# A change to a kernel

A Trainium2 kernel in Tile. Each change is traced through the code before it is run; then its result is given, and at the end why.

## The reference

~~~python
import numpy as np
import jax
import jax.numpy as jnp
def _softmax(x, axis=-1):
    return jax.nn.softmax(x, axis=axis)
def _gelu(x):
    return jax.nn.gelu(x, approximate=True)
def _silu(x):
    return jax.nn.silu(x)
def _sigmoid(x):
    return jax.nn.sigmoid(x)
def _layernorm(x, axis=-1, eps=1e-05):
    m = jnp.mean(x, axis=axis, keepdims=True)
    v = jnp.var(x, axis=axis, keepdims=True)
    return (x - m) / jnp.sqrt(v + eps)
def _scatter_add(tgt, idx, src, axis=0):
    return tgt.at[idx].add(src)
def _segment_sum(src, seg, n):
    return jax.ops.segment_sum(src, seg, n)
kernel_name = 'mk_gnn_resnorm_d1_gnn_r8_658456'
def setup_inputs(seed: int=0):
    np.random.seed(seed)
    _w = jnp.asarray
    def _rec_inputs():
        import jax
        import jax.numpy as jnp
        _gk = jax.random.key(seed)
        x = -0.0005121 + 1.001 * jax.random.normal(jax.random.fold_in(_gk, 1), (12500, 64), jnp.float32)
        src = jax.random.randint(jax.random.fold_in(_gk, 2), (400000,), 0, 12500, jnp.int32)
        dst = jnp.minimum((12500 * jax.random.uniform(jax.random.fold_in(_gk, 3), (400000,)) ** 2.0).astype(jnp.int32), 99999)
        _o = jnp.argsort(dst, stable=True)
        src = src[_o]
        dst = dst[_o]
        edge_attr_64 = -9.77346e-05 + 0.999888 * jax.random.normal(jax.random.fold_in(_gk, 12), (400000, 64), jnp.float32)
        return (x, src, dst, edge_attr_64)
    x, src, dst, edge_attr_64 = _rec_inputs()
    def _L0_gnn_setup():
        import jax, jax.numpy as jnp
        import numpy as np
        N_NODES = 6250
        N_EDGES = 100000
        NDIM_IN = 64
        EDIM = 64
        NDIM_OUT = 64
        key = jax.random.key(seed)
        ks = jax.random.split(key, 8)
        def xav(k, shape):
            fan_in, fan_out = (shape[0], shape[-1])
            std = np.sqrt(2.0) * np.sqrt(2.0 / (fan_in + fan_out))
            return jax.random.normal(k, shape, dtype=jnp.float32) * std
        return {'nfeats': jax.random.normal(ks[0], (N_NODES, NDIM_IN), dtype=jnp.float32), 'efeats': jax.random.normal(ks[1], (N_EDGES, EDIM), dtype=jnp.float32), 'W_ne': xav(ks[2], (NDIM_IN + EDIM, NDIM_OUT)), 'W_attn': xav(ks[3], (2 * NDIM_IN + EDIM, 1)), 'b_attn': jnp.zeros((1,), dtype=jnp.float32), 'W_out': xav(ks[4], (NDIM_IN + NDIM_OUT, NDIM_OUT)), 'src': jax.random.randint(ks[5], (N_EDGES,), 0, N_NODES, dtype=jnp.int64 if jax.config.jax_enable_x64 else jnp.int32), 'dst': jax.random.randint(ks[6], (N_EDGES,), 0, N_NODES, dtype=jnp.int64 if jax.config.jax_enable_x64 else jnp.int32)}
    _L0_gnn_all = _L0_gnn_setup()
    _L0_gnn_in = {k: v for k, v in _L0_gnn_all.items() if k in ('W_ne', 'W_attn', 'b_attn', 'W_out')}
    del _L0_gnn_all
    return {'x': x, 'src': src, 'dst': dst, 'edge_attr_64': edge_attr_64, 'L0_gnn_W_ne': _L0_gnn_in['W_ne'], 'L0_gnn_W_attn': _L0_gnn_in['W_attn'], 'L0_gnn_b_attn': _L0_gnn_in['b_attn'], 'L0_gnn_W_out': _L0_gnn_in['W_out']}
def reference(x, src, dst, edge_attr_64, L0_gnn_W_ne, L0_gnn_W_attn, L0_gnn_b_attn, L0_gnn_W_out):
    import jax
    import jax.numpy as jnp
    def _L0_gnn_ref(nfeats, efeats, W_ne, W_attn, b_attn, W_out, src, dst):
        import jax, jax.numpy as jnp
        import numpy as np
        N_NODES = 6250
        N_EDGES = 100000
        NDIM_IN = 64
        EDIM = 64
        NDIM_OUT = 64
        N = nfeats.shape[0]
        h_src = nfeats[src]
        h_dst = nfeats[dst]
        z_att = jnp.concatenate([h_src, h_dst, efeats], axis=-1)
        e = jax.nn.leaky_relu(z_att @ W_attn + b_attn, negative_slope=0.01)[:, 0]
        m = jnp.concatenate([h_src, efeats], axis=-1) @ W_ne
        emax = jax.ops.segment_max(e, dst, num_segments=N)
        ex = jnp.exp(e - emax[dst])
        denom = jax.ops.segment_sum(ex, dst, num_segments=N)
        alpha = ex / denom[dst]
        z = jax.ops.segment_sum(alpha[:, None] * m, dst, num_segments=N)
        out = jax.nn.relu(jnp.concatenate([nfeats, z], axis=-1) @ W_out)
        return out
    x = _layernorm(x + _L0_gnn_ref(x, edge_attr_64, L0_gnn_W_ne, L0_gnn_W_attn, L0_gnn_b_attn, L0_gnn_W_out, src, dst), axis=-1)
    return x
_drawn_inputs = setup_inputs
def setup_inputs(seed=0):
    import zlib
    import numpy as np
    out = dict(_drawn_inputs(seed))
    spreads = {}
    factors = {}
    for name, (base, spread) in spreads.items():
        noise = np.random.default_rng([zlib.crc32(name.encode()), seed]).standard_normal(out[name].shape)
        drawn = base * np.exp(spread * noise) if base else spread * noise
        out[name] = jnp.asarray(drawn.astype(out[name].dtype))
    for name, factor in factors.items():
        out[name] = (out[name] * factor).astype(out[name].dtype)
    return out
~~~

## The kernel

This version passes the check below. Parts that the changes do not touch are left out, as marked.

~~~python
from contextlib import ExitStack, nullcontext
import concourse.bass as bass
import concourse.tile as tile
from concourse import mybir
from concourse.bass import ds
from concourse.masks import make_identity
from concourse._compat import with_exitstack
F32 = mybir.dt.float32
I32 = mybir.dt.int32
AF = mybir.ActivationFunctionType
OP = mybir.AluOpType
AX = mybir.AxisListType
P = 128
T = 4
GE = P * T
# ... lines 16 to 21 left out
S = 48
BG = 32
BIG = 6
LOWS = 6
SG = 4
BS = 16
DO = BS + 1
# ... lines 29 to 40 stand in the diff
NOD = NODS[-1][1]
DBL = 2
HB = 4
RING = 2048
# ... lines 45 to 52 left out
def sorted_path(ctx, tc, x, dst, idx, edge, w_ne, w_attn, b_attn, w_out, out, flag):
    nc = tc.nc
    N, D = x.shape
    E = edge.shape[0]
    NB = (N + P - 1) // P
    NFULL = N // P
    TAIL = N - NFULL * P
    NG = idx.shape[0]
    REST = E - (NG - 1) * GE
    RP = REST // T
    assert REST == P and NG % BG
    within = "a destination is a node"
    const = ctx.enter_context(tc.tile_pool(name="const", bufs=1))
    dram = ctx.enter_context(tc.tile_pool(name="dram", bufs=1, space=bass.MemoryType.DRAM))
# ... lines 67 to 74 left out
    DG = sum(ROUNDS)
    BD = max(ROUNDS)
    assert DO + BD <= BG
    begins = [sum(ROUNDS[:d]) for d in range(DB + 1)]
    left = NG - DG - sum(sizes)
    while left > 0:
        sizes.insert(0, min(left, BS))
        left -= sizes[0]
    starts = [DG + sum(sizes[:k]) for k in range(len(sizes))]
    def width(g):
        q = min(1.0, (g + 1) / NG)
        return min(S, int(42 * q + 7) // 4 * 4)
    widths = [width(b0 + G) for b0, G in zip(starts, sizes)]
    NK = len(sizes)
    chunk_sizes = [n for n, many in CHUNKS for _ in range(many)]
    chunk_ends = {sum(chunk_sizes[:c + 1]): n for c, n in enumerate(chunk_sizes)}
    assert HC * ND == P and HC * D <= 512 and sum(chunk_sizes) == DG == NODS[-1][0]
    def nodes_of(g):
        return next(n for upto, n in NODS if g < upto)
    def each_of(g):
        return next(n for upto, n in EACHS if g < upto)
# ... lines 96 to 100 left out
    edges_ = sorted({*begins, *(upto for upto, _ in NODS), *(upto for upto, _ in EACHS)})
    spans = list(zip(edges_, edges_[1:]))
# ... lines 103 to 117 left out
    wins = [dram.tile([P, S], F32, name=f"wins{k}") for k in range((NG + P - 1) // P)]
# ... lines 119 to 133 left out
    places = const.tile([P, NB * NOD], I16, name="places")
    nc.gpsimd.iota(places, pattern=[[1, NB * NOD]], base=0, channel_multiplier=0,
                   allow_small_or_imprecise_dtypes=True)
    s_src = const.tile([P, NB], F32, name="s_src")
    low, place = (const.tile([P, T, DG], F32, name=n) for n in ("low", "place"))
    high, slot_ = (const.tile([P, T, DG], BF16, name=n) for n in ("high", "slot_"))
# ... lines 140 to 150 left out
    counts = const.tile([P, NB, ND], F32, name="counts")
# ... lines 152 to 159 left out
    feats = loop.enter_context(tc.tile_pool(name="feats", bufs=ZB))
    tiny = loop.enter_context(tc.tile_pool(name="tiny", bufs=2))
    psum = loop.enter_context(tc.tile_pool(name="psum", bufs=2, space=bass.MemoryType.PSUM))
    def cut(bank, *widths):
        at, out_ = 0, []
        for w in widths:
            out_.append(bank[:, at:at + w])
            at += w
        assert at <= 512
        return out_
    fixed = psum.tile([P, 512], F32, name="fixed", bufs=1)
    slots, w_edge, alpha, win, ysum, scrap = cut(fixed, S, D, T * BG, SG * S, SG * T, 8)
    w_edge = w_edge.unsqueeze(1)
    alpha0 = alpha
    alpha = alpha.rearrange("p (t g) -> p t g", t=T)
    win = win.rearrange("p (g s) -> p g s", g=SG)
    ysum = ysum.rearrange("p (g t) -> p g t", g=SG)
    soft = psum.tile([P, 512], F32, name="soft", bufs=1)
# ... lines 178 to 189 stand in the diff
        for a, b in zip(begins, begins[1:]):
            nc.sync.dma_start(out=srcs[:, a:b], in_=idx[a:b].rearrange("g p c -> p g c"))
        return srcs
    def dense_limits():
        fit = pre.tile([P, 2, DG], F32, name="fit", bufs=1)
        at = 0
        for upto, n in NODS:
            nc.gpsimd.memset(fit[:, 0, at:upto], 1.0 - n)
            nc.gpsimd.memset(fit[:, 1, at:upto], -float(min(FIT, n)))
# ... lines 199 to 205 stand in the diff
        nc.scalar.activation(ends_, srcs[:, :, T:2 * T].rearrange("p g t -> p t g"), AF.Copy)
        nc.vector.tensor_scalar(parted[0], ids_, 7, None, op0=OP.logical_shift_right)
        nc.scalar.activation(high, parted[0], AF.Copy)
        nc.vector.tensor_scalar(parted[1], ids_, P - 1, None, op0=OP.bitwise_and)
        nc.scalar.activation(low, parted[1], AF.Copy)
        def wide(a):
            return a.unsqueeze(1).to_broadcast([P, T, DG])
        nc.vector.tensor_tensor(slot_, ends_, wide(d0b[:, 0:DG]), op=OP.subtract)
        nc.vector.tensor_tensor(ends_, slot_, wide(fit[:, 0]), op=OP.add)
        nc.vector.tensor_reduce(fars[:, NK:NK + 1], ends_, axis=AX.XY, op=OP.max)
        nc.vector.tensor_tensor(place, high, wide(fit[:, 1]), op=OP.mult)
        nc.vector.tensor_tensor(place, place, slot_, op=OP.subtract)
# ... lines 218 to 225 stand in the diff
        srcs = chunks.tile([P, BS, 2 * T], I32, name="srcs", bufs=3)
        last = g0 + G == NG
        if last:
            nc.vector.memset(srcs, 0)
            nc.sync.dma_start(out=srcs[0:RP, G - 1], in_=idx[NG - 1, P - RP:P])
        for a in range(0, G - last, SG if k == 0 else G):
            b = min(a + (SG if k == 0 else G), G - last)
            nc.sync.dma_start(out=srcs[:, a:b], in_=idx[g0 + a:g0 + b].rearrange("g p c -> p g c"))
        return srcs
    def as_floats(k, srcs):
        G = sizes[k]
        nc.scalar.activation(pp[:, :, 0:G], srcs[:, 0:G, T:2 * T].rearrange("p g t -> p t g"), AF.Copy)
    def slots_of(k):
        g0, G = starts[k], sizes[k]
        drel = chunks.tile([P, T, BG], F32, name="drel", bufs=3)
        nc.vector.tensor_tensor(drel[:, :, 0:G], pp[:, :, 0:G],
                                d0b[:, g0:g0 + G].unsqueeze(1).to_broadcast([P, T, G]), op=OP.subtract)
# ... lines 243 to 248 left out
    def in_turn(loads):
        ahead_ = None
        for load in loads:
            if ahead_ is not None:
                tc.add_manual_dep(load.ins, ahead_.name,
                                  mybir.DependencyInfo(mybir.DependencyClass.Sync, mybir.DependencyReason.DATA),
# ... lines 255 to 261 stand in the diff
                                      "(g p t) f -> p g (t f)", p=P, t=T))
                for a in range(0, whole, HALF))
        if whole < n:
            nc.sync.dma_start(out=ze[0:RP, n - 1],
                              in_=edge[E - REST:E, :].rearrange("(p t) f -> p t f", t=T))
        return ze
    issued = []
    def gather(g0, n, srcs, b0, plain):
        zx = feats.tile([P, SG, T, EW + D], F32, name="zx")
        for g in range(n):
            for t in range(T):
                r = RP if g0 + g == NG - 1 else P
                at = srcs[0:r, g0 + g - b0, t:t + 1]
                issued.append(nc.gpsimd.indirect_dma_start(
                    out=zx[0:r, g, t, 1:EW] if plain else zx[0:r, g, t, 0:EW], out_offset=None,
                    in_=x[:, :] if plain else table[:, :],
                    in_offset=bass.IndirectOffsetOnAxis(ap=at, axis=0)).ins)
# ... lines 279 to 284 left out
    def ahead_of(g0, n, b0):
        Sk = widths[starts.index(b0)]
        ze = early.pop(g0) if g0 in early else edges(g0, n)
        wrow = tiny.tile([P, SG, S], F32, name="wrow")[:, :, 0:Sk]
        for k in range(g0 // P, (g0 + n - 1) // P + 1):
            a, b1 = max(g0, k * P), min(g0 + n, (k + 1) * P)
            by = nc.sync if b0 > DG else nc.scalar
            by.dma_start(out=wrow[:, a - g0:b1 - g0, :],
                              in_=wins[k][a - k * P:b1 - k * P, 0:Sk].unsqueeze(0).to_broadcast([P, b1 - a, Sk]))
        fetched[g0] = ze, wrow
    def rows_of(g0, n):
        assert g0 + n < NG or n == 1
        return RP if g0 + n == NG else P
    def scores(g0, n, zx, drel, b0, plain):
# ... lines 299 to 301 left out
        ze, wrow = fetched.pop(g0)
        nc.scalar.activation(win[0:r, 0:n, 0:Sk], wrow[0:r, 0:n, :], AF.Copy)
        nc.scalar.activation(zx[0:r, 0:n, :, EW:EW + D], ze[0:r, 0:n], AF.Copy)
# ... lines 305 to 318 left out
        at = pr[:, :, :, 0:Sk]
# ... lines 320 to 325 left out
    def dense_edges(g0, n, name, by_group):
# ... lines 327 to 334 left out
        else:
            def one(g):
                at = (to[:, g // 2 * 2 * T:(g // 2 * 2 + 2) * T].rearrange("p (t g) f -> p t g f", g=2)[:, :, g % 2, :]
# ... lines 338 to 355 left out
        nc.scalar.activation(flat_, row, AF.Square, bias=p_col)
# ... lines 357 to 365 left out
    def look_rows(g0, n, loads):
        ed, wrow = loads
        many = nodes_of(g0)
        assert many == nodes_of(g0 + n - 1)
        pr = feats.tile([P, SG, T, D], F32, name="pr", bufs=1)
        total = tiny.tile([P, 2, EACH, T], F32, name="total")[:, :, 0:n]
        nc.vector.tensor_tensor(pr[:, 0:n], ed[:, 0:n], w_edge.unsqueeze(1).to_broadcast([P, n, T, D]), op=OP.mult)
        nc.vector.tensor_reduce(total[:, 0], pr[:, 0:n], axis=AX.X, op=OP.add)
        at = pr[:, 0].rearrange("p t f -> p (t f)")[:, 0:n * T * many].rearrange("p (g t n) -> p g t n", g=n, n=many)
        nc.vector.tensor_tensor(at, slots[:, 0:many].unsqueeze(1).unsqueeze(1).to_broadcast([P, n, T, many]),
                                slot_[:, :, g0:g0 + n].rearrange("p t g -> p g t").unsqueeze(3).to_broadcast([P, n, T, many]),
                                op=OP.is_equal)
        nc.vector.tensor_tensor(at, at, wrow[:, 0:n].unsqueeze(2).to_broadcast([P, n, T, many]), op=OP.mult)
        nc.vector.tensor_reduce(total[:, 1], at, axis=AX.X, op=OP.add)
        y0 = kept_at(g0)
        nc.vector.tensor_tensor(y_dense[:, :, y0:y0 + n].rearrange("p t g -> p g t"), total[:, 0], total[:, 1], op=OP.add)
    def look_scores(g, found):
        pr = feats.tile([P, SG, T, D], F32, name="pr", bufs=1)
        hits = pr.rearrange("p g t f -> p (g t f)")[:, 0:T * NB].rearrange("p (t h) -> p t h", t=T)
        nc.vector.tensor_tensor(hits, count_[:, 0:NB].unsqueeze(1).to_broadcast([P, T, NB]),
                                high[:, :, g:g + 1].to_broadcast([P, T, NB]), op=OP.is_equal)
# ... lines 387 to 391 left out
    def dense_counts(g):
        highs, lows = [], []
        wide = NB * min(FIT, nodes_of(g))
        for t in range(T):
            hi = big().rearrange("l p t -> l (p t)")[:, 0:wide]
            nc.scalar.activation(hi, places[:, 0:wide], AF.Square, bias=place[:, t, g:g + 1])
            nc.scalar.activation(hi, hi, AF.Relu, scale=-1.0, bias=1.0)
            lows.append(work.tile([P, P], F32, name="lows", bufs=LOWS))
            nc.vector.tensor_scalar(lows[t], count_, low[:, t, g:g + 1], kept[:, t, kept_at(g):kept_at(g) + 1],
                                    op0=OP.is_equal, op1=OP.mult)
            highs.append(hi)
# ... lines 403 to 415 stand in the diff
            rel[0:1, g:g + 1], engines=(EngineType.DVE,), min_val=0, max_val=ND - nodes_of(g),
            skip_runtime_bounds_check_because=within)
# ... lines 418 to 426 stand in the diff
            skip_runtime_bounds_check_because=within)
        at = counts[:, :, ds(vs[0], 1)]
        nc.vector.tensor_scalar(at, at, fac, None, op0=OP.mult)
    def dense_weights(g0, n):
        many = nodes_of(g0)
        w = tiny.tile([P, T * EACH * NOD], F32, name="wd", bufs=1)[:, 0:T * EACH * many]
        w = w.rearrange("p (t g n) -> p t g n", t=T, n=many)
        for j in range(n):
            nc.vector.tensor_tensor(w[:, :, j], slots[:, 0:many].unsqueeze(1).to_broadcast([P, T, many]),
                                    slot_[:, :, g0 + j:g0 + j + 1].to_broadcast([P, T, many]), op=OP.is_equal)
# ... lines 437 to 439 left out
    def node_of(g):
        _, vs = nc.values_load_multi_w_load_instructions(
            dn[0:1, g:g + 1], engines=(EngineType.DVE,), min_val=0, max_val=DN - 1,
            skip_runtime_bounds_check_because=within)
        return vs[0]
    def edge_products(g0, n, ep, w, bank_):
        many = nodes_of(g0)
        z = bank_[:, T * NB:T * NB + (n + n % 2) * many].rearrange("p (g n) -> p g n", n=many)
        flat_ = ep.rearrange("p a f -> p (a f)")
        for h in range(0, n, 2):
            of = flat_[:, h * T * D:min(h + 2, EACH) * T * D]
# ... lines 451 to 454 left out
            for i, (rows_, cols) in enumerate(steps):
                nc.tensor.matmul(z[:, h:h + 2], rows_, cols, start=(i == 0), stop=(i + 1 == len(steps)), skip_group_check=True)
        return g0, n, z
    def edge_sum(g0, n, z):
        for c in range(n + n % 2):
            of = slice(c % 2 * D, (c % 2 + 1) * D)
            at = acce[of, ds(node_of(g0 + min(c, n - 1)), nodes_of(g0))]
            nc.vector.tensor_tensor(at, at, z[of, c, :], op=OP.add)
    def node_products(g0):
        pairs = psum.tile([P, SG, P], F32, name="pg", bufs=4).rearrange("p a b -> p (a b)")
        for h0 in range(0, NB, HC):
            m = min(HC, NB - h0)
            nc.tensor.matmul(pairs[0:m * ND, 0:m * D], counts[:, h0:h0 + m, :].rearrange("l h n -> l (h n)"),
                             xall[:, h0:h0 + m, 1:EW], start=(h0 == 0), stop=(h0 + m == NB), skip_group_check=True)
# ... lines 469 to 483 left out
    def node_sum(g0, z):
        at = accd[0:D, ds(node_of(g0), ND)]
        nc.vector.tensor_tensor(at, at, z, op=OP.add)
# ... lines 487 to 498 left out
    def neighbours(k, d=None):
        g0, G = starts[k], sizes[k]
# ... lines 501 to 506 left out
        for to, g0, n in rows_:
            for h in range(HQ):
# ... lines 509 to 513 left out
                if n > r0:
                    at = dst[(g0 + r0) * GE + h * P - 1:(g0 + r0) * GE + h * P]
# ... lines 516 to 528 left out
        nc.scalar.activation(same, step, AF.Relu, bias=1.0)
# ... lines 530 to 533 left out
        nc.scalar.activation(mask, pen, AF.Relu, bias=1.0)
# ... lines 535 to 687 left out
    def add_in(g0, n, pg, b0, fac):
        Sk = widths[starts.index(b0)]
        _, vs = nc.values_load_multi_w_load_instructions(
# ... lines 691 to 699 left out
    before = ExitStack()
# ... lines 701 to 733 left out
    nc.sync.dma_start(out=meet, in_=dst[DG * GE - 1:DG * GE + 1].unsqueeze(0))
    sd = pre.tile([P, NB], F32, name="sd", bufs=1)
    NW = len(wins)
    d0p = pre.tile([P, NW], I32, name="d0p", bufs=1)
    wks = [counts.rearrange("p h n -> p (h n)")[:, k * S:(k + 1) * S] for k in range(NW)]
    nc.scalar.activation(w_dst, attn[:, D:2 * D], AF.Copy)
    nc.scalar.activation(w_src, attn[:, 0:D], AF.Copy)
# ... lines 741 to 743 left out
    with before:
        def window(k):
            nc.gpsimd.indirect_dma_start(
                out=wks[k], out_offset=None, in_=sdflat.rearrange("(r s) -> r s", s=S),
                in_offset=bass.IndirectOffsetOnAxis(ap=d0p[:, k:k + 1], axis=1))
        def dots(c0, c1, by, to):
            prod = pre.tile([P, 2 * CB, D], F32, name="prod")
            n = c1 - c0
            nc.vector.tensor_tensor(prod[:, :n, :], xall[:, c0:c1, 1:EW],
                                    by.unsqueeze(1).to_broadcast([P, n, D]), op=OP.mult)
# ... lines 754 to 758 left out
        nc.scalar.dma_start(out=sdflat[NB * P:SD].unsqueeze(0), in_=zero)
        nc.sync.dma_start(out=d0p[:, 0:NW - 1], in_=dst[0:(NW - 1) * P * GE].rearrange("(k p e) -> p k e", p=P, e=GE)[:, :, 0])
        nc.sync.dma_start(out=d0p[0:NG - (NW - 1) * P, NW - 1:NW],
                          in_=dst[(NW - 1) * P * GE:E].rearrange("(e o) -> e o", o=1)[0:E - (NW - 1) * P * GE:GE, :])
        with tc.manual_schedule(engines={EngineType.DVE, EngineType.Pool, EngineType.Activation, EngineType.PE, EngineType.SP}):
            lots0 = [(g0, SG) for g0 in range(DG, DG + sizes[0], SG)]
            ahead = [gather(g0, n, lists[0], DG, True) for g0, n in lots0[:2]]
            for c0 in range(0, NB, CB):
                dots(c0, min(c0 + CB, NB), w_dst, sd[:, c0:min(c0 + CB, NB)])
            nc.vector.tensor_scalar(sd, sd, b_col, None, op0=OP.add)
            psd = psum.tile([P, SG, P], F32, name="pg", bufs=4)[0:NB, 0, :]
            nc.tensor.transpose(psd, sd, ident)
            sdt = pre.tile([NB, P], F32, name="sdt", bufs=1)
            nc.vector.tensor_copy(sdt, psd)
            nc.scalar.dma_start(out=sdflat[0:NB * P].rearrange("(b p) -> b p", p=P), in_=sdt)
            neighbours(0)
            for g0, n in lots0[:3]:
                early[g0] = edges(g0, n)
            for c0 in range(0, NB, 2 * CB):
                c1 = min(c0 + 2 * CB, NB)
                dots(c0, c1, w_src, xall[:, c0:c1, 0])
                nc.sync.dma_start(
                    out=table[c0 * P:c1 * P, :].rearrange("(b p) f -> p b f", p=P),
                    in_=xall[:, c0:c1, :])
            pwt = psum.tile([P, SG, P], F32, name="pg", bufs=4)
# ... lines 784 to 793 left out
            for g0 in range(0, NG, 3 * P):
                n = min(3 * P, NG - g0)
                pb = psum.tile([P, SG, P], F32, name="pg", bufs=4).rearrange("p k n -> p (k n)")
                nc.tensor.matmul(pb[:, :n], ones_row, d0f[:, g0:g0 + n], start=True, stop=True)
                nc.scalar.activation(d0b[:, g0:g0 + n], pb[:, :n], AF.Copy)
            nc.vector.tensor_scalar(dn, d0f[:, 0:DG + 1], float(DN - 1), None, op0=OP.min)
            relf = pre.tile([1, DG], F32, name="relf", bufs=1)
            at = 0
            for n, many in CHUNKS:
                chunked = [a.rearrange("o (c g) -> o c g", g=n) for a in (relf[:, at:at + n * many], d0f[:, at:at + n * many])]
                nc.vector.tensor_tensor(chunked[0], chunked[1], chunked[1][:, :, 0:1].to_broadcast([1, many, n]), op=OP.subtract)
                at += n * many
            room = pre.tile([1, DG], F32, name="room", bufs=1)
            for a, b in spans:
                nc.vector.memset(room[:, a:b], float(ND - nodes_of(a)))
            over_ = pre.tile([1, DG], F32, name="over_", bufs=1)
            nc.vector.tensor_tensor(over_, relf, room, op=OP.subtract)
            nc.vector.tensor_reduce(fars[0:1, NK + len(spans):NK + len(spans) + 1], over_, axis=AX.X, op=OP.max)
            nc.vector.tensor_tensor(relf, relf, room, op=OP.min)
            nc.vector.tensor_scalar(rel, relf, 0.0, None, op0=OP.max)
            nc.vector.tensor_scalar(d0i, d0i, RING - 1, None, op0=OP.bitwise_and)
            window(0)
            ahead += [gather(g0, n, lists[0], DG, True) for g0, n in lots0[2:]]
            for k in range(1, NW):
                window(k)
            nc.scalar.activation(s_src, xall[:, :, 0], AF.Copy)
            nc.scalar.activation(count_, places[:, 0:P], AF.Copy)
            parted_row = pre.tile([DG, P, T], I32, name="parted_row", bufs=1)
            nc.vector.tensor_scalar(parted_row, ids[:, :, 0:T], P - 1, None, op0=OP.bitwise_and)
            low_row = pre.tile([DG, P, T], BF16, name="low_row", bufs=1)
            nc.scalar.activation(low_row, parted_row, AF.Copy)
# ... lines 825 to 828 left out
            nc.vector.tensor_tensor(of_next[:, 2:3], of_next[:, 2:3], of_next[:, 3:4], op=OP.is_equal)
# ... lines 830 to 832 left out
            nc.vector.tensor_scalar(earlies[:, NK + 2:NK + 3], d0b[:, DG:DG + 1], -1.0, float(DN - 1), op0=OP.mult, op1=OP.add)
        last_of_front = nc.vector.memset(scrap_row, 0.0).ins
    work = loop.enter_context(tc.tile_pool(name="work", bufs=2))
# ... lines 836 to 838 left out
    def late_of(k):
        nc.vector.tensor_scalar(lates[:, k:k + 1], d0b[:, starts[k] + sizes[k] - 1:starts[k] + sizes[k]],
                                float(S - RING - zeroed[-1] * P), None, op0=OP.add)
    def raised():
# ... lines 843 to 848 left out
        pbad = psum.tile([P, SG, P], F32, name="pg", bufs=4)[0:1, 0, 0:4]
# ... lines 850 to 872 left out
    def x_part(c0, xtt, po, opens):
        for j in range(0, size_of(c0), 2):
            nc.tensor.matmul(po[:, j:j + 2, :], xtt[:, j // 2, :], twice, start=opens and j == 0, stop=False,
                             skip_group_check=True)
# ... lines 877 to 884 left out
    def behind_front(c0, po):
        unwrap(c0)
        for j in range(size_of(c0)):
            nc.tensor.matmul(po[:, j, :], sums_of(c0, j), both, start=False, stop=True,
                             skip_group_check=True)
        return c0, po
    def finish2(c0, xtt):
# ... lines 892 to 895 left out
        for j in range(n):
            nc.tensor.matmul(po[:, j, :], sums_of(c0, j), both, start=False, stop=bool(c0), skip_group_check=True)
            if not c0:
                nc.tensor.matmul(po[:, j, :], acce[:, j * P:(j + 1) * P], edge_both, start=False, stop=True,
                                 skip_group_check=True)
# ... lines 901 to 934 left out
    due = [[] for _ in sizes]
    k = 0
    for c0 in (DBL, *range(NBC, NB, NBC)):
        share = min(1.0, (c0 + size_of(c0)) * P / N) ** 0.5
        need = E * share + LATE * (E * share * (1.0 - share)) ** 0.5 + GE / 4
        while k + 1 < len(sizes) and starts[k + 1] * GE < need:
            k += 1
        due[k].append(c0)
    with loop:
        carry = None
        done = []
        lots = [[(g0, min(SG, b0 + G - g0)) for g0 in range(b0, b0 + G, SG)] for b0, G in zip(starts, sizes)]
# ... lines 947 to 951 left out
        def add_up(most=SG * BG):
            while sums and most:
# ... lines 954 to 960 left out
        def some_products():
            if later:
                k, g0, n, zx, w, b0, fac, g, pg = later[0]
                pg = bank(k) if pg is None else pg
                upto = min(n, g + SG // 2)
                products(k, pg, zx, w, range(g, upto), n=n if g == 0 else None)
                later[0][7:] = [upto, pg]
                if upto == n:
                    later.pop(0)
                    behind.append((g0, n, pg, b0, fac))
        looks, counting, open_counts = list(range(DG)), [], []
# ... lines 972 to 980 stand in the diff
            for n in range(4):
                next(steps)
                between_(n)
            try:
                next(steps)
                assert False
            except StopIteration as end:
                return end.value
        with tc.manual_schedule(engines={EngineType.PE, EngineType.DVE, EngineType.Activation, EngineType.SP, EngineType.Pool}):
            ready, turns = {}, []
            resting, batch_looks, batch_counts = None, [], []
            for k in range(2):
                as_floats(k, lists[k])
                ready[k] = slots_of(k)
            about = between(0)
            at_ends(*about)
            nc.scalar.dma_start(out=wins[0], in_=wks[0])
            ahead_of(*flat[0])
            turned_x, ready_x, open_ = finish0(DBL), None, None
            block0 = edges_of = chunk_of = opened = fac_d = summed = shared = None
            for k, G in enumerate(sizes):
                b0 = starts[k]
                final = k + 1 == len(sizes)
                srcs, drel = lists.pop(k), ready.pop(k)
                more = k + 2 < len(sizes)
                if more:
# ... lines 1007 to 1013 stand in the diff
                    resting = at_rest.pop(0) if at_rest and joined is None and len(alike(list(counting))) == len(counting) else None
                    assert resting is None or resting + 1 < DB or cleaned[-1] >= 2 * NBC
                if k + 1 < len(sizes):
# ... lines 1017 to 1020 left out
                for i, (g0, n) in enumerate(lots[k]):
                    if g0 in follows:
                        ahead_of(*follows[g0])
                    if k and i == 0 and batch_looks:
                        loads = look_loads(batch_looks[0], len(batch_looks))
                        rows_ahead = [look_row(batch_looks[0])]
                    if joined is not None and i == 0:
                        nc.scalar.activation(yraw[:, :, DO:DO + ROUNDS[joined]], y_dense[:, :, kept_at(begins[joined]):kept_at(begins[joined]) + ROUNDS[joined]], AF.Copy)
                    if k == 0 and i == len(lots[k]) - 1:
                        for j in range(1, NW):
                            m = min(P, NG - j * P)
                            nc.sync.dma_start(out=wins[j][0:m, :], in_=wks[j][0:m])
                    hot = scores(g0, n, tiles[i], drel, b0, k == 0)
                    if i == 0:
                        if chunk_of is not None:
                            opened = node_products(chunk_of)
                        if edges_of or batch_looks or chunk_of is not None:
# ... lines 1038 to 1040 left out
                    parts.append((g0, n, tiles[i], hot))
                    if k and i == 1 and (batch_looks or batch_counts or joined is not None):
                        add_up()
                    if k and i < min(2, len(batch_looks)):
                        turns.append(look_turn(rows_ahead.pop(0)))
                        if i + 1 < len(batch_looks):
                            rows_ahead.append(look_row(batch_looks[i + 1]))
                    if k and i == 1 and batch_looks:
                        seen.append((batch_looks[0], look_products(turns.pop(0), shared)))
                    if k == 1 and i == 1:
# ... lines 1051 to 1058 stand in the diff
                        finish3(*open_)
                        open_ = None
                    if i == 0:
                        about = lines_of(*about)
                        if turned_x:
                            ready_x, turned_x = finish1(*turned_x), None
                        if due[k] and not final:
                            nc.vector.tensor_scalar(earlies[:, k:k + 1], d0b[:, starts[k + 1]:starts[k + 1] + 1],
                                                    -float((due[k][-1] + size_of(due[k][-1])) * P), None, op0=OP.add)
# ... lines 1068 to 1072 left out
                    if resolved_at is not None and not looks and not counting and not batch_counts and k >= resolved_at + 1:
# ... lines 1074 to 1080 left out
                    if final and i == 1:
                        assert block0 == ()
# ... lines 1083 to 1086 left out
                        assert NB - NBC // 2 <= c0 < NB
                        x1 = finish1(*finish0(c0))
                        fronts.append(front(*x1, pps[:, 3 * P:512].rearrange("p (j d) -> p j d", d=D), False))
                node_z = None
                def dense_step(n):
# ... lines 1092 to 1099 left out
                    if n in (0, 3):
                        while open_counts:
                            dense_sum(*open_counts.pop(0))
                    if n > 1 and behind:
                        sums.append(behind.pop(0))
                    add_up(1)
                    for _ in range(2 if n == 0 else 1):
# ... lines 1107 to 1114 left out
                    if n + 1 < len(batch_looks):
                        if n:
                            turns.append(look_turn(rows_ahead.pop(0)))
                            if n + 2 < len(batch_looks):
# ... lines 1119 to 1125 stand in the diff
                    at = node_of(fac_at[0])
                    for a1 in (accd[:, ds(at, 1)], acce[:, ds(at, 1)]):
                        nc.vector.tensor_scalar(a1, a1, fac_d, None, op0=OP.mult)
                    fac_d = None
                if joined is not None:
                    d, dense_carry = joined, carry_d
                    nc.scalar.activation(kept[:, :, kept_at(begins[d]):kept_at(begins[d]) + ROUNDS[d]], alpha[:, :, DO:DO + ROUNDS[d]], AF.Copy)
                    if joint is not None:
                        assert fac_d is None
# ... lines 1135 to 1138 left out
                while later:
# ... lines 1140 to 1143 left out
                assert not seen and (not final or not open_counts)
                sums.extend(behind)
                behind.clear()
                if final:
                    for i, (g0, n, zx, w) in enumerate(lasts):
                        pg = bank(k)
                        products(k, pg, zx, w, range(n), rows_of(g0, n), n)
                        sums.append((g0, n, pg, b0, fac if i == 0 else None))
# ... lines 1152 to 1154 left out
                if batch_counts:
                    edges_of = (batch_counts[0], len(batch_counts), rows_again,
                                dense_weights(batch_counts[0], len(batch_counts)))
                    if batch_counts[-1] + 1 in chunk_ends:
                        chunk_of = batch_counts[-1] + 1 - chunk_ends[batch_counts[-1] + 1]
# ... lines 1160 to 1162 left out
                if done and ready_x:
                    assert done.pop(0) == ready_x[0]
# ... lines 1165 to 1189 left out
def general_path(ctx, tc, x, dst, idx, edge, w_ne, w_attn, b_attn, w_out, out):
    nc = tc.nc
    N, D = x.shape
    E = edge.shape[0]
    NB = (N + P - 1) // P
    NFULL = N // P
    TAIL = N - NFULL * P
    NG = idx.shape[0]
# ... lines 1198 to 1200 left out
    const = ctx.enter_context(tc.tile_pool(name="const", bufs=1))
    dram = ctx.enter_context(tc.tile_pool(name="dram", bufs=1, space=bass.MemoryType.DRAM))
# ... lines 1203 to 1234 left out
    with tc.tile_pool(name="pre", bufs=2) as pre:
# ... lines 1236 to 1262 left out
    with tc.tile_pool(name="rng", bufs=1) as rng, \
            tc.tile_pool(name="rngp", bufs=1, space=bass.MemoryType.PSUM) as rngp:
# ... lines 1265 to 1288 left out
        hi = rng.tile([P, 1], F32, name="hi")
        nc.vector.tensor_scalar(lo, part, float(P), None, op0=OP.mult)
# ... lines 1291 to 1296 left out
        nc.vector.tensor_scalar(met, pmin, hi, None, op0=OP.is_le)
# ... lines 1298 to 1331 left out
    work = ctx.enter_context(tc.tile_pool(name="work", bufs=2))
    tiny = ctx.enter_context(tc.tile_pool(name="tiny", bufs=4))
# ... lines 1334 to 1369 left out
        nc.scalar.activation(pen, pd, AF.Abs, bias=negslot, scale=FAR)
# ... lines 1371 to 1379 left out
    def maxima(b, pd, pen, psc):
# ... lines 1381 to 1391 left out
        bias = tiny.tile([P, 3], F32, name="bias")
        nc.vector.tensor_scalar(bias, sb, top, None, op0=OP.subtract)
        nc.vector.tensor_copy(sb[:, 2:3], top)
        nc.scalar.activation(pd, m, AF.Exp, bias=bias[:, 0:1])
        low = work.tile([P, T, P], F32, name="low")
        nc.scalar.activation(low, m, AF.Exp, bias=bias[:, 1:2], scale=SLOPE)
# ... lines 1398 to 1417 left out
    with tc.tile_pool(name="psum", bufs=2, space=bass.MemoryType.PSUM) as psum:
# ... lines 1419 to 1446 left out
    with tc.tile_pool(name="fin", bufs=2) as fin, \
            tc.tile_pool(name="finp", bufs=2, space=bass.MemoryType.PSUM) as finp:
# ... lines 1449 to 1537 left out
def kernel(x, src, dst, edge_attr_64, L0_gnn_W_ne, L0_gnn_W_attn, L0_gnn_b_attn, L0_gnn_W_out):
# ... lines 1539 to 1554 left out
    for name, a in arrays.items():
        a = np.ascontiguousarray(a)
        maps[f"in_{name}_dram"] = a
        args.append(nc.dram_tensor(f"in_{name}_dram", a.shape, mybir.dt.from_np(a.dtype),
                                   kind="ExternalInput").ap())
    args.append(nc.dram_tensor("out_0_dram", arrays["x"].shape, F32, kind="ExternalOutput").ap())
# ... lines 1561 to 1564 left out
~~~

## The check

Each version is built for the chip and then run in the instruction-level simulator with its race detector on. The run must end, and the outputs must be finite and agree with the reference within bounds. A version can fail by a data race, a semaphore race, a deadlock, NaN or inf, wrong values, a read of memory that it has not written, or a refusal by the build. The simulator fills memory that was never written with NaN and refuses most reads of bytes that still belong to an earlier tile. Tile gives a tile its slot at its first write; tiles of one tag take their slots in the order in which the code first writes them, while other ready work may be reordered; a deadlock over slots is found when the kernel is built. The race detector takes semaphore waits and drains, with what follows from them, as order. Queue order serves between TensorE's matmuls and transposes, except in the row-tile case below; on another engine it does not order a compute instruction's write after an earlier compute instruction's read, whatever the distance. It also counts as data races, when nothing orders them, two engines on one PSUM bank and 32-partition quadrant, reads included; two matmuls from different row tiles of one tiling mode into one bank and quadrant; and two Pool instructions in which different Q7 cores both read or both write the same 16 partitions, the cores being counted from each operand's start partition. A wait on an engine's compute instruction covers its earlier compute instructions. Most reads of SBUF or PSUM bytes last written under another tensor's name are refused, padding included.

## Change 1, to the kernel above

~~~diff
--- before.py
+++ after.py
@@ -29,12 +29,12 @@
 HQ = 4
 EW = 65
 ZB = 8
-ROUNDS = (12, 12, 12, 12, 12, 12, 12, 12, 8)
+ROUNDS = (12, 12, 12, 12, 12, 12, 12, 12, 12, 12)
 DB = len(ROUNDS)
-EACHS = ((104, 3),)
-EACH = EACHS[0][1]
-CHUNKS = ((36, 1), (12, 2), (6, 1), (9, 1), (6, 4), (5, 1))
-NODS = ((18, 2), (36, 3), (60, 4), (87, 5), (104, 6))
+EACHS = ((84, 4), (120, 3))
+EACH = max(n for _, n in EACHS)
+CHUNKS = ((36, 1), (12, 2), (8, 3), (6, 6))
+NODS = ((16, 2), (36, 3), (60, 4), (87, 5), (108, 6), (120, 7))
 FIT = 5
 ND = 32
 HC = 4
@@ -178,12 +178,12 @@
     yraw, ev, scan1, scan2 = cut(soft, T * BG, P, P, P)
     yraw = yraw.rearrange("p (t g) -> p t g", t=T)
     lines = psum.tile([P, 512], F32, name="lines", bufs=1)
-    ends, ini, pp, w_src = cut(lines, 2 * P, 8, T * BS, D)
+    ends, ini, pp, w_src, seventh = cut(lines, 2 * P, 8, T * BS, D, NB)
     pp = pp.rearrange("p (t g) -> p t g", t=T)
     ends = ends[0:1].rearrange("o (k i) -> o k i", k=2)
     pps = psum.tile([P, 512], F32, name="pps", bufs=1)
     pens, sixth, count_ = cut(pps, 2 * P, P, P)
-    sixth, w_dst = sixth[:, 0:NB], sixth[:, 0:D]
+    more_nodes, w_dst = (sixth[:, 0:NB], seventh), sixth[:, 0:D]
     pens = pens[0:1].rearrange("o (k i) -> o k i", k=2)
     def dense_list():
         srcs = pre.tile([P, DG, 2 * T], I32, name="dense_srcs", bufs=1)
@@ -199,7 +199,7 @@
             at = upto
         return fit
     def dense_places(srcs, fit):
-        assert max(n for _, n in NODS) <= FIT + 1
+        assert max(n for _, n in NODS) <= FIT + len(more_nodes)
         ids_ = srcs[:, :, 0:T].rearrange("p g t -> p t g")
         parted = [pre.tile([P, T, DG], I32, name="parted") for _ in range(2)]
         ends_ = pre.tile([P, T, DG], F32, name="ends_", bufs=1)
@@ -218,8 +218,9 @@
         for a, b in spans:
             if nodes_of(a) > FIT:
                 moved = pre.tile([P, T, b - a], F32, name="moved", bufs=1)
-                nc.vector.tensor_scalar(moved, high[:, :, a:b], FIT - 1.0, -float(FIT * (NB - 1)), op0=OP.mult, op1=OP.add)
-                nc.vector.scalar_tensor_tensor(moved, slot_[:, :, a:b], float(FIT), moved, op0=OP.is_equal, op1=OP.mult)
+                nc.vector.tensor_scalar(moved, slot_[:, :, a:b], 1.0 - NB, None, op0=OP.mult)
+                nc.vector.scalar_tensor_tensor(moved, high[:, :, a:b], FIT - 1.0, moved, op0=OP.mult, op1=OP.add)
+                nc.vector.scalar_tensor_tensor(moved, slot_[:, :, a:b], FIT - 0.5, moved, op0=OP.is_ge, op1=OP.mult)
                 nc.vector.tensor_tensor(place[:, :, a:b], place[:, :, a:b], moved, op=OP.add)
     def listed(k):
         g0, G = starts[k], sizes[k]
@@ -255,7 +256,7 @@
                                   reason="one large load in flight")
             ahead_ = load.ins
     def edges(g0, n):
-        ze = feats.tile([P, SG, T, D], F32, name="ze", bufs=3)
+        ze = feats.tile([P, SG, T, D], F32, name="ze", bufs=2)
         whole = min(n, NG - 1 - g0)
         in_turn(nc.sync.dma_start(out=ze[:, a:min(a + HALF, whole)].rearrange("p g t f -> p g (t f)"),
                                   in_=edge[(g0 + a) * GE:(g0 + min(a + HALF, whole)) * GE, :].rearrange(
@@ -403,13 +404,14 @@
         to = psum.tile([P, SG, P], F32, name="pg", bufs=4).rearrange("p a b -> p (a b)")[:, 0:wide]
         for t in range(T):
             nc.tensor.matmul(to, lows[t], highs[t], start=(t == 0), stop=(t == T - 1))
-        if nodes_of(g) > FIT:
+        for j in range(nodes_of(g) - FIT):
+            at = wide + j * NB
             hi = big().rearrange("l p t -> l (p t)")[:, 0:T * NB].rearrange("l (t h) -> l t h", t=T)
             for t in range(T):
-                nc.scalar.activation(hi[:, t], places[:, wide:wide + NB], AF.Square, bias=place[:, t, g:g + 1])
+                nc.scalar.activation(hi[:, t], places[:, at:at + NB], AF.Square, bias=place[:, t, g:g + 1])
             nc.scalar.activation(hi, hi, AF.Relu, scale=-1.0, bias=1.0)
             for t in range(T):
-                nc.tensor.matmul(sixth, lows[t], hi[:, t], start=(t == 0), stop=(t == T - 1), skip_group_check=True)
+                nc.tensor.matmul(more_nodes[j], lows[t], hi[:, t], start=(t == 0), stop=(t == T - 1), skip_group_check=True)
         return g, to
     def dense_sum(g, to):
         _, vs = nc.values_load_multi_w_load_instructions(
@@ -418,9 +420,9 @@
         n = min(FIT, nodes_of(g))
         at = counts[:, :, ds(vs[0], n)]
         nc.vector.tensor_tensor(at, at, to.rearrange("p (h n) -> p h n", n=n), op=OP.add)
-        if nodes_of(g) > FIT:
-            at = counts[:, :, ds(vs[0] + FIT, 1)]
-            nc.vector.tensor_tensor(at, at, sixth.unsqueeze(2), op=OP.add)
+        for j in range(nodes_of(g) - FIT):
+            at = counts[:, :, ds(vs[0] + FIT + j, 1)]
+            nc.vector.tensor_tensor(at, at, more_nodes[j].unsqueeze(2), op=OP.add)
     def dense_keep(g, fac):
         _, vs = nc.values_load_multi_w_load_instructions(
             rel[0:1, g:g + 1], engines=(EngineType.DVE,), min_val=0, max_val=ND - nodes_of(g),
@@ -972,9 +974,9 @@
         seen, dense_carry, resolved_at, at_rest = [], None, None, []
         joined = None
         loads = rows_again = None
-        def alike(todo):
+        def alike(todo, ends_=chunk_ends):
             n = 0
-            while n < min(each_of(todo[0]) if todo else 0, len(todo)) and not (n and todo[n] in edges_) and not (n and todo[n] in chunk_ends):
+            while n < min(each_of(todo[0]) if todo else 0, len(todo)) and not (n and todo[n] in edges_) and not (n and todo[n] in ends_):
                 n += 1
             return [todo.pop(0) for _ in range(n)]
         def drawn(steps, between_):
@@ -1007,7 +1009,7 @@
                     lists[k + 2] = listed(k + 2)
                 if k:
                     joined = resting
-                    batch_looks = alike(looks)
+                    batch_looks = alike(looks, ())
                     batch_counts = alike(counting)
                     if batch_looks and batch_looks[-1] + 1 in begins:
                         at_rest.append(round_of(batch_looks[-1]))
@@ -1051,8 +1053,9 @@
                         nc.vector.memset(counts, 0.0)
                     if k and i == 2 and batch_looks:
                         look_rows(batch_looks[0], len(batch_looks), loads)
-                    if k and i == 1 and batch_counts:
-                        open_counts.append(dense_counts(batch_counts[0]))
+                    if k and i in (1, 2):
+                        for g in batch_counts[i - 1:i] if i == 1 or len(batch_counts) > 3 else ():
+                            open_counts.append(dense_counts(g))
                     if i == 3 and batch_counts:
                         rows_again = dense_edges(batch_counts[0], len(batch_counts), "ep", False)
                     if open_ and i == (0 if final or chunk_of is not None else 1):
@@ -1119,7 +1122,7 @@
                                 rows_ahead.append(look_row(batch_looks[n + 2]))
                         seen.append((batch_looks[n + 1], look_products(turns.pop(0), spare())))
                     if n > 1:
-                        for g in batch_counts[1:2] if n == 2 else batch_counts[2:]:
+                        for g in batch_counts[-2:-1] if n == 2 and len(batch_counts) > 2 else batch_counts[1:][-1:] if n == 3 else ():
                             open_counts.append(dense_counts(g))
                 fac, joint, carry, carry_d = drawn(softmax(k, about, carry, joined, dense_carry if joined is not None else None), dense_step)
                 if fac_d is not None and k > fac_at[1]:
~~~

### Trace

1. The hunks in order.
 - Constants: `ROUNDS` becomes ten twelves, so DG is 120. `EACHS`, `CHUNKS` and `NODS` follow, with `EACH` 4 and `NOD` 7.
 - PSUM cut: `seventh` is a new NB-column slice of bank `lines`; `more_nodes` pairs it with `sixth` in bank `pps`.
 - `dense_places`: the assert, and the arithmetic of `moved`.
 - `edges`: tag `ze` drops from 3 slots to 2.
 - `dense_counts`, `dense_sum`: one node past FIT becomes a loop over j.
 - `alike`: takes `ends_`; looks pass `()`.
 - Lot loop and `dense_step`: counts may also be made at i=2, and the slices at n=2 and n=3 change.

2. Constants. N=12500 gives NB=98; E=400000 gives NG=782 and REST=128=P. The chunks sum to 36+24+24+36=120, which equals DG and `NODS[-1][0]`. BD=12 and DO=17 give 29 <= 32. `parted_row` has 120 partitions, which is legal. The build asserts on printed lines hold.

3. Bank `lines`: 256+8+64+64+98=490 <= 512. `seventh` is columns 392..489, disjoint from `ends`, `ini`, `pp` and `w_src`. Its matmul has `start=(t == 0)`. The Trainium skill's PSUM page says this clears written bits over the whole bank and quadrants, not data. Would an open group in `lines` be hurt? No printed line opens a group there across a `dense_counts`; `pp` is written by ACT. The writers of `ends` are left out. Engine against engine in this bank is ordered because all slices belong to one tile.

4. Arithmetic of `moved`. Without it place is -(5*high+slot). Slot 5+j must give -(490+98j+high). The difference is 4*high-97*(5+j). The new lines form `slot*(1-98)`, add `high*4`, and keep the result where slot >= 4.5. For slot 5, high 97: -485+388=-97, added to -490 gives -587, and 490+97=587. For slot 6, high 0: -582-6=-588, and 490+98=588. For slot 4 the mask is 0. `places` has 686 columns, so j=1 ends at 490+98+98=686, in bounds. Integers up to 120 are exact in bf16, and those up to 686 in I16.

5. Counts coverage. Length 4: i=1 takes [0], i=2 takes [1], n=2 takes `[-2:-1]`=[2], n=3 takes [3]. Length 3: i=1 [0], n=2 [1], n=3 [2]. Length 2: [0], then n=3 gives [1]. Length 1: [0], then `[1:][-1:]` is empty. Each group is counted once.

6. Can two open counts overwrite `sixth`? Two are open together only when `len(batch_counts) > 3`, that is, below group 84, where nodes are at most 5 and the j loop is empty. From 84 on batches are 3: [0] is summed at n=0, [1] is summed at n=3 before [2] is made. The sum of [2] lies in left-out lines, at the old place. The extra `pg` tile at i=2 takes one of 4 slots; whether four others are open then depends on left-out lines.

7. Looks with 4: i=0 turns row 0, i=1 turns row 1 and fetches row 2, n=1 turns row 2 and fetches row 3, n=2 turns row 3. Products are 0 at i=1, then 1, 2, 3 at n=0, 1, 2. `look_rows` uses n*T*many <= 4*4*5=80, or 3*4*7=84, of 256 columns.

8. `edge_products`: T*NB=392 plus 4*7=28 is 420 <= 512. For n=3, h=2 the slice `of` now has two groups' width because EACH is 4. Is the fourth group, never written, read? `edge_sum` runs c to 3 and adds c=3 to node g0+2, so an odd last group is split over two halves of its own rows. Which columns of `of` are taken stands in lines 451 to 454; a choice by n reads only group 2. The printed lines do not show a read of group 3.

9. `ze` with 2 slots. `for g0, n in lots0[:3]` first-writes three tiles in the front, so the third tile's load on SP waits for the ACT copy of the first in `scores`. Does that copy need anything SP issues later? It needs `wrow`, issued by `nc.scalar` since b0 = DG; `wins[0]`, also `nc.scalar`; `window(0)`, whose `d0p` loads stand before; and `zx`, gathered from `x`, not `table`. The table stores and `listed(2)` come after the stalled DMA, but no printed ACT, DVE or Pool step ahead of the copy reads them. A DMA of a `pre` tile in left-out lines could close a cycle. In steady state `ahead_of` holds the current and the next tile: two.

10. Node range. With dst = 12500*u^2, edge 61440 falls near node 295, against 221 before, while `DBL` is 2. `finish2` reads `acce` for the first block only. Are nodes 256 to 295 lost? `earlies[NK+2]` holds DN-1-d0[DG], a guard that raises the flag when the dense part runs past DN. DN itself is left out. If it is 256, the flag sends the work to `general_path`, correct though slow. If DN is larger, how those nodes are finished is left out too.

11. Chunk windows. d0[119]-d0[114] is about 24, and the limit is 32-7=25; groups 60 to 119 elsewhere stay below their limits. An excess is clamped by `room` and flagged through `fars`, so no index leaves `counts`.

12. SBUF. `ze` gives back 4 KiB; `ep` and similar tiles grow by about 1 KiB each, the [P,T,DG] tiles by up to 256 bytes. Growth is small.

13. Weighing. No printed line shows a certain fault. The riskiest access is the third `ze` load into two slots, closed by the first lot's inputs being on other queues or loaded earlier. The node range past 256 follows, closed by the guard on `d0b[:, DG:DG + 1]`. A pass is the forecast, with a slot deadlock and wrong values as the remaining risks.

Verdict before the run: it passes the check (chance of passing: 66 in 100).

### Result

The version produced NaN or inf.

~~~text
NonfiniteError: wins1_88 has 6144 nan elements, 100%
~~~

## Trying a fix

The 6144 NaN elements of `wins1_88` are 100% of the elements read: the DRAM tile `wins[1]` was unwritten when read. `ROUNDS` moves DG from 104 to 120. `starts[0]` is DG, so the sparse lots begin at 120, 124, 128. At lot 124, `ahead_of(*follows[g0])` (likely the next lot) fetches group 128, for which `g0 // P` is 1. The stores of `wins[1]` onward come later in program order, under `k == 0 and i == len(lots[k]) - 1`; at i = 1 too the fetch stands first. With DG = 104 the first batch, at most 16 groups, and its following lot ended by 124. The repair must store `wins[1]` before that fetch. Storing it beside `wins[0]` suffices: `wins[2]` starts only at group 256, and dense groups stay below 128.

~~~diff
--- before.py
+++ after.py
@@ -997,5 +997,6 @@
             about = between(0)
             at_ends(*about)
-            nc.scalar.dma_start(out=wins[0], in_=wks[0])
+            for j in range(2):
+                nc.scalar.dma_start(out=wins[j], in_=wks[j])
             ahead_of(*flat[0])
             turned_x, ready_x, open_ = finish0(DBL), None, None
@@ -1030,5 +1031,5 @@
                         nc.scalar.activation(yraw[:, :, DO:DO + ROUNDS[joined]], y_dense[:, :, kept_at(begins[joined]):kept_at(begins[joined]) + ROUNDS[joined]], AF.Copy)
                     if k == 0 and i == len(lots[k]) - 1:
-                        for j in range(1, NW):
+                        for j in range(2, NW):
                             m = min(P, NG - j * P)
                             nc.sync.dma_start(out=wins[j][0:m, :], in_=wks[j][0:m])
~~~

The store of `wins[1]` now precedes every `ahead_of`, and Tile orders the later row reads after it. Its source comes from `window(1)`, already in the front, and is complete at 128 rows. ACT now waits for that Pool gather, whose printed inputs are loaded earlier, so no cycle shows; no slot or space is added. The lone third group in `edge_products`, the two `ze` slots and the node range past 256 could still hide a second fault. Chance of passing: 72 in 100.

The patched version passed the check.

The run bears out the cause: with only the store of `wins[1]` moved, the NaN is gone and nothing hidden behind it failed; the patched version was not run on a chip. The patch cures the fault. ACT now waits for `window(1)`, behind the `lots0[2:]` gathers, before its later work. If `follows` names the next lot, a store at i = 0 of the first batch would also precede the fetch. What `follows` holds was a guess, marked "likely". Whether the dense nodes past 256 raised the flag, so that the passing output came from `general_path`, rests on left-out lines.

## Why change 1 failed

A read of a DRAM tile waits only for writes earlier in program order; a store that comes later cannot supply it. That follows from the code's order and the stated NaN fill. Before the change, the group numbers alone kept the first batch's prefetch inside `wins[0]`; no dependency did. On a chip the load would take whatever HBM held as attention terms (not run).

The trace in hindsight. No step traced `ahead_of` at the boundary of `wins`. Step 2 computed DG as 120 but did not carry it into `starts` and `g0 // P`. Step 9 came nearest: "It needs `wrow`, issued by `nc.scalar` since b0 = DG; `wins[0]`, also `nc.scalar`". That holds for the first lot's copy, which is all it asked about. The later lots of batch 0 were not traced, although both the store and the prefetch were printed in one loop body. Dividing 128 by P would have shown the read of a tile with no writer yet.

Step 13 then named the third `ze` load as the riskiest access and forecast a pass, without asking who writes each moved read. Its "No printed line shows a certain fault" overlooked that loop body. The patched version passed with that load in place. The recounts in steps 3, 4, 5 and 11 (490 columns, -587 and -588, the batch slices, about 24 nodes) stand.

To carry over. When a change moves the start of a range that indexes tiles by `g // P`, trace every read of those tiles, prefetches included, and find for each the write that stands earlier in program order.
